# A change to a kernel

A Trainium2 kernel in raw Bass. Each change is traced through the code before it is run; then its result is given, and at the end why.

## The inputs

From the reference program:

~~~python
kernel_name = 'mk_adj_resnorm_d2_adj_r2_9432c3'
~~~

The reference program's inputs, by name, type and shape:

~~~text
x: float32 [5120, 64]
adj: float32 [5120, 5120]
L0_gnn_W_u: float32 [64, 64]
L0_gnn_diag_u: float32 [2048]
L0_gnn_par_u: float32 [2]
L0_gnn_W_i: float32 [64, 64]
L0_gnn_diag_i: float32 [3072]
L0_gnn_par_i: float32 [2]
L0_gnn_ln_gamma: float32 [64]
L0_gnn_ln_beta: float32 [64]
L1_gnn_W: float32 [64, 64]
L1_gnn_b: float32 [64]
~~~

## The kernel

This version passes the check below. Parts that the changes do not touch are left out, as marked.

~~~python
import concourse.bass as bass
from concourse import mybir
from contextlib import ExitStack
N = 5120
F = 64
P = 128
NB = N // P
JW = 512
JB = JW // P
NJ = N // JW
CB = 4
NQ = NB // CB
GB = 8
NG = NB // GB
RES = 2
USERS = 2048 // P
HS = NG * JB
Q32 = 32
NS = 9
UNITS = 2
UQ = 4
SPARE = NB // CB * RES - NS
T_GROUPS = 7
ACT_MOVES = [(a, c) for a in range(4) for c in range(4) if (a + c) % 2]
POOL_MOVES = [(a, c) for a in range(4) for c in range(4) if (a + c) % 2 == 0]
ACT_COPIES = [(a, d) for a in range(4) for d in range(1, 4) if (a + d) % 2]
DVE_COPIES = [(a, d) for a in range(4) for d in range(1, 4) if (a + d) % 2 == 0]
EPS = 1e-5
FIRST_CUTS = ([0, 1, 2, 3, 4, 5], [6, 7, 8, 9])
CUTS = ([0, 1, 2, 3, 8, 9], [4, 5, 6, 7])
WARM = 4
def build(nc, x, adj, W_u, diag_u, par_u, W_i, diag_i, par_i, gamma, beta, W1, b1, out):
    f32 = mybir.dt.float32
    bf16 = mybir.dt.bfloat16
    ALU = mybir.AluOpType
    ACT = mybir.ActivationFunctionType
    AX = mybir.AxisListType.X
    x_rows = x.rearrange("(b p) f -> p b f", p=P)
    out_rows = out.rearrange("(b p) f -> p b f", p=P)
    adj_rows = adj.rearrange("(b p) j -> p b j", p=P)
    ctx = ExitStack()
    with ctx:
        def sb(name, shape, dt=f32):
            return ctx.enter_context(nc.sbuf_tensor(name, shape, dt))
        def sem(name):
            return ctx.enter_context(nc.semaphore(name))
# ... lines 47 to 50 left out
        WB = CB // RES
        X = sb("X", [P, NB, F])
        E = sb("E", [P, NB, F])
        T = [sb(f"T{i}", [P, JB, 4, F]) for i in range(2)]
        before = T[1][:, :, :, :].rearrange("p b d f -> p (b d f)")
        after = T[0][:, :, :, :].rearrange("p b d f -> p (b d f)")
        zeros = before[:, 0:256].bitcast(bf16)
        WM = before[:, 256:256 + 3 * P].rearrange("p (w n) -> p w n", n=P)
        diag = before[0:NB, 640:640 + P]
        W_out = sb("W_out", [P, P])
        Y = [after[:, i * GB * F:(i + 1) * GB * F].rearrange("p (b f) -> p b f", f=F) for i in range(2)]
# ... lines 62 to 66 left out
        spare = [v.rearrange("p (b j) -> p b j", b=CB) for v in eighths]
        turn = [sb(f"turn{i}", [P, JW]) for i in range(2)]
        C = sb("C", [P, GB, F])
# ... lines 70 to 73 left out
        ident = sb("ident", [P, P])
        centre = sb("centre", [P, P])
        pairs = sb("pairs", [P, 2])
        gamma_col = sb("gamma_col", [P, 1])
# ... lines 78 to 81 left out
        beta_b = sb("beta_b", [P, F])
        bias_b = sb("bias_b", [P, F])
# ... lines 84 to 87 left out
        dinv = sb("dinv", [P, NB])
        mask = scale
        rsum = sb("rsum", [P, GB])
        var = sb("var", [P, GB])
        std = sb("std", [P, GB])
# ... lines 93 to 98 left out
        psum = ctx.enter_context(nc.psum_tensor("psum", [P, 8, 512], f32))
        bank = [psum[:, i, :] for i in range(8)]
        acc = psum[:, 0:4, :]
        half = [slice(0, F), slice(F, 2 * F)]
# ... lines 103 to 106 left out
        o_turn = [bank[4 + i][:, 0:JB * F].rearrange("p (b f) -> p b f", f=F) for i in range(2)]
# ... lines 108 to 111 left out
        x_loaded = [sem(f"x_loaded{g}") for g in range(NG)]
        consts_loaded = sem("consts_loaded")
        scales_loaded = sem("scales_loaded")
        weights_loaded = [sem(f"weights_loaded{i}") for i in range(3)]
# ... lines 116 to 123 left out
        spare_loaded = [sem(f"spare_loaded{i}") for i in range(SPARE)]
        chunk_summed = sem("chunk_summed")
        chunk_cut = sem("chunk_cut")
        moved_act = sem("moved_act")
        moved_pool = sem("moved_pool")
        unit_used = sem("unit_used")
        turned_used = sem("turned_used")
        chunk_swept = sem("chunk_swept")
        out_stored = [sem(f"out_stored{i}") for i in range(2)]
        pool_chain = sem("pool_chain")
        weights_zeroed = sem("weights_zeroed")
# ... lines 135 to 151 left out
        h_done = sem("h_done")
# ... lines 153 to 162 left out
        std_h_ready = sem("std_h_ready")
        std_y_ready = sem("std_y_ready")
# ... lines 165 to 170 left out
        oT_ready = sem("oT_ready")
        o_turned = sem("o_turned")
        o_read = sem("o_read")
# ... lines 174 to 179 left out
        finish_chain = sem("finish_chain")
        def feat(v, n=GB):
            return v[:, :].unsqueeze(1).to_broadcast([P, n, F])
        def rows(v, n=GB, f=F):
            return v.unsqueeze(2).to_broadcast([P, n, f])
        def chunk(step, q):
            return slot[(step * NQ + q) % NS]
        def loads_before(i):
            return len(range(i, NJ * NQ, NS))
        def cuts_by(c):
            first, then = FIRST_CUTS if c < NQ else CUTS
            return c // NQ * NQ + (first + then).index(c % NQ) + 1
        def cuts_of(step, qs):
            return max(cuts_by(step * NQ + q) for q in qs)
        def resident(s, q):
            m = q + 1 if s == 0 else q
            if s == 0 or q == 0:
                return spare[m], spare_loaded[m], 1
            i = ((NJ - RES + s) * NQ + q) % NS
            return slot[i][:, :, :], slot_loaded[i], loads_before(i)
        pair = [resident(m % RES, m // RES)[0].rearrange("p b j -> p (b j)").rearrange("p (b j) -> p b j", b=WB)
                for m in range(RES * NQ)]
        block = ctx.enter_context(nc.Block())
        @block.sync
        def _(sp):
            def load(view, landed, q, J):
                sp.dma_start(view, adj_rows[:, q * CB:(q + 1) * CB, J * JW:(J + 1) * JW]).then_inc(landed, 16)
            sp.dma_start(diag[0:USERS, :], diag_u.rearrange("(b p) -> b p", p=P)).then_inc(scales_loaded, 16)
            sp.dma_start(diag[USERS:NB, :], diag_i.rearrange("(b p) -> b p", p=P)).then_inc(scales_loaded, 16)
            sp.dma_start(par[:, 0:2], par_u.unsqueeze(0).to_broadcast([P, 2])).then_inc(scales_loaded, 16)
            sp.dma_start(par[:, 2:4], par_i.unsqueeze(0).to_broadcast([P, 2])).then_inc(scales_loaded, 16)
            for c in range(NJ * NQ):
                if c >= NS:
                    n = c - NS
                    if n % NQ == NQ - 1:
                        sp.wait_ge(t_done, n // NQ + 1)
                    else:
                        sp.wait_ge(chunk_summed, n // NQ * (NQ - 1) + n % NQ + 1)
                    sp.wait_ge(chunk_cut, cuts_by(n))
                load(slot[c % NS][:, :, :], slot_loaded[c % NS], c % NQ, (c // NQ + RES) % NJ)
            for m in range(SPARE):
                if m == 0:
                    sp.wait_ge(moved_act, NJ * len(ACT_MOVES))
                    sp.wait_ge(moved_pool, NJ * len(POOL_MOVES))
                elif m in (2, 5):
                    sp.wait_ge(h_done, 1 if m == 2 else 2)
                elif m == 9:
                    sp.wait_ge(h_done, 3)
                load(spare[m], spare_loaded[m], max(m - 1, 0), 1 if m == 0 else 0)
            for k in range(1, NJ // RES):
                for m in range(RES * NQ):
                    s, q = m % RES, m // RES
                    if k == 1 and q == NQ - 1:
                        sp.wait_ge(acc_done, s + 1)
                    elif k == 1:
                        sp.wait_ge(chunk_swept, m + 1)
                    else:
                        sp.wait_ge(chunk_swept, RES * (NQ - 1) + (k - 2) * RES * NQ + m + 1)
                    sp.dma_start(pair[m], adj_rows[:, m * WB:(m + 1) * WB, k * RES * JW:(k + 1) * RES * JW])\
                      .then_inc(resident(s, q)[1], 16)
        @block.gpsimd
        def _(pool):
            chain = [0]
            def link(ins):
                chain[0] += 1
                ins.then_inc(pool_chain, 1)
                pool.wait_ge(pool_chain, chain[0])
            def put(v, value, pattern, base):
                return nc.gpsimd.affine_select(out=v, in_=v, compare_op=ALU.not_equal, fill=value,
                                               base=base, pattern=pattern, channel_multiplier=1)
            for w in (WM[:, 0, :], WM[:, 2, :], W_out[:, :]):
                nc.gpsimd.memset(w, 0.0).then_inc(weights_zeroed, 1)
            link(nc.gpsimd.memset(ident[:, :], 0.0))
            put(ident[:, :], 1.0, [[-1, P]], 0).then_inc(ident_ready, 1)
            nc.gpsimd.memset(zeros, 0.0).then_inc(zeros_ready, 1)
            link(nc.gpsimd.memset(WM[:, 1, :], 0.0))
            for h in half:
                link(nc.gpsimd.memset(WM[h, 1, h], -1.0 / F))
            put(WM[:, 1, :], 1.0 - 1.0 / F, [[-1, P]], 0).then_inc(centre_ready, 1)
            nc.gpsimd.memset(eps_col[:, :], EPS).then_inc(eps_ready, 1)
            nc.gpsimd.memset(E[:, :, F - 1:F], 1.0).then_inc(ones_ready, 1)
            pool.wait_ge(centre_ready, 1)
            nc.gpsimd.tensor_copy(centre[:, :], WM[:, 1, :]).then_inc(centre_ready, 1)
            link(nc.gpsimd.memset(pairs[:, :], 0.0))
            for i, h in enumerate(half):
                nc.gpsimd.memset(pairs[h, i:i + 1], 1.0).then_inc(pairs_ready, 1)
                pool.wait_ge(pairs_ready, i + 1)
            link(nc.gpsimd.memset(fold[:, :], 0.0))
            link(put(fold[:, :], 1.0, [[-1, F]], 0))
            put(fold[:, :], 1.0, [[-1, F]], -F).then_inc(fold_ready, 1)
            link(nc.gpsimd.memset(fold_t[:, :], 0.0))
            link(nc.gpsimd.memset(fold_t[:, F - 1:F], -1.0))
            for h in range(2):
                link(put(fold_t[:, 0:F - 1], 1.0, [[-1, F - 1]], -h * F))
                link(put(fold_t[:, F - 1:F], 0.0, [[0, 1]], -(h * F + F - 1)))
                put(fold_t[:, F:F + 1], 1.0, [[0, 1]], -(h * F + F - 1)).then_inc(fold_ready, 1)
                pool.wait_ge(fold_ready, 2 + h)
            pool.wait_ge(consts_loaded, 16 * 4)
            for g in range(NG):
                pool.wait_ge(e_ready, g + 1)
                Xg = X[:, g * GB:(g + 1) * GB, :]
                link(nc.gpsimd.tensor_scalar(Xg, Xg, 2.0, None, ALU.mult))
                nc.gpsimd.tensor_tensor(Xg, Xg, feat(beta_b), ALU.add).then_inc(residual_ready, 1)
            pool.wait_ge(residual_ready, NG)
            moves = 0
            for step in range(NJ):
                pool.wait_ge(chunk_cut, cuts_of(step, (8, 9)))
                if step >= 1:
                    pool.wait_ge(turned_used, step)
                for a, c in POOL_MOVES:
                    nc.gpsimd.tensor_copy(turned[c * Q32:(c + 1) * Q32, a, :, :],
                                          cut_last[a * Q32:(a + 1) * Q32, c, :, :]).then_inc(moved_pool, 1)
                    moves += 1
                    pool.wait_ge(moved_pool, moves)
            for g in range(NG):
                Xg = X[:, g * GB:(g + 1) * GB, :]
                pool.wait_ge(rstd_ready, g + 1)
                nc.gpsimd.tensor_tensor(Xg, Xg, rows(rstd_y[:, g, :]), ALU.mult).then_inc(x1_ready, 1)
                pool.wait_ge(x1_ready, g + 1)
        @block.scalar
        def _(act):
            def load_x(g):
                act.dma_start(X[:, g * GB:(g + 1) * GB, :], x_rows[:, g * GB:(g + 1) * GB, :])\
                   .then_inc(x_loaded[g], 16)
            def load_w(i, to, w):
                for r in half:
                    act.dma_start(to[r, r], w).then_inc(weights_loaded[i], 16)
            load_x(0)
            act.wait_ge(weights_zeroed, 3)
            load_w(0, WM[:, 0, :], W_u)
            load_x(1)
            load_w(1, WM[:, 2, :], W_i)
            for g in range(2, NG):
                load_x(g)
            for v, d in ((beta_b, beta), (bias_b, b1)):
                act.dma_start(v[:, :], d.unsqueeze(0).to_broadcast([P, F])).then_inc(consts_loaded, 16)
            for h in half:
                act.dma_start(gamma_col[h, :], gamma.rearrange("(f o) -> f o", o=1)).then_inc(consts_loaded, 16)
            load_w(2, W_out, W1)
            act.wait_ge(eps_ready, 1)
            nc.scalar.activation(std_h[0][:, 0:1], eps_col[:, :], ACT.Sqrt)
            for g in range(NG):
# ... lines 322 to 325 left out
            def spread_T(step):
                act.wait_ge(t_ready, 2 * step + 1)
                for a, d in ACT_COPIES:
                    c = (a + d) % 4
                    nc.scalar.activation(T[step % 2][a * Q32:(a + 1) * Q32, :, d, :],
                                         T[step % 2][c * Q32:(c + 1) * Q32, :, 0, :], ACT.Copy).then_inc(spread_act, 1)
            def move(step):
                act.wait_ge(chunk_cut, cuts_of(step, (8, 9)))
                if step >= 1:
                    act.wait_ge(turned_used, step)
                for a, c in ACT_MOVES:
                    nc.scalar.activation(turned[c * Q32:(c + 1) * Q32, a, :, :],
                                         cut_last[a * Q32:(a + 1) * Q32, c, :, :], ACT.Copy).then_inc(moved_act, 1)
# ... lines 339 to 344 left out
            def h_sums(g):
                if g < NG - 1:
                    return acc[:, :, g * P:(g + 1) * P].rearrange("p a (k r) -> p a k r", r=Q32)
                return bank[4].rearrange("p (a k r) -> p a k r", k=CB, r=Q32)
            def copy_hT(g):
                act.wait_ge(h_done, 2 if g < NG - 1 else 3)
                if g == NG - 1:
                    act.wait_ge(h_turned, 1)
                nc.scalar.activation(hT[g].rearrange("p (k a r) -> p a k r", k=CB, r=Q32), h_sums(g),
                                     ACT.Copy).then_inc(hT_ready, 1)
            def square_h(g):
                if g == NG - 1:
                    act.wait_ge(h_summed, 1)
                nc.scalar.activation(hh[g].rearrange("p (k a r) -> p a k r", k=CB, r=Q32), h_sums(g),
                                     ACT.Square).then_inc(hh_ready, 1)
            def root_h(g):
                act.wait_ge(h_summed, g + 1)
                if g >= 2:
                    act.wait_ge(h_read, g - 1)
                nc.scalar.activation(std_h[g % 2][:, :], sums[:, 0, :], ACT.Sqrt, bias=eps_col[:, 0:1],
                                     scale=1.0 / F).then_inc(std_h_ready, 1)
            def copy_yT(g):
                act.wait_ge(y_turned, g + 1)
                if g >= 1:
                    act.wait_ge(y_summed, g)
                else:
                    act.wait_ge(h_summed, 2)
                nc.scalar.activation(yy, y_turn, ACT.Square).then_inc(yy_ready, 1)
                if g >= 1:
                    act.wait_ge(yw_done, g)
                nc.scalar.activation(xT[1], y_turn, ACT.Copy).then_inc(yT_ready, 1)
            def root_y(g):
                act.wait_ge(y_summed, g + 1)
                if g >= 2:
                    act.wait_ge(rstd_ready, g - 1)
                nc.scalar.activation(std_y[g % 2][:, :], sums[:, 1, :], ACT.Sqrt, bias=eps_col[:, 0:1],
                                     scale=1.0 / F).then_inc(std_y_ready, 1)
            copy_hT(0)
            square_h(0)
            copy_hT(1)
            square_h(1)
            root_h(0)
            for g in (2, 3):
                copy_hT(g)
                square_h(g)
            root_h(1)
            copy_yT(0)
            root_y(0)
            copy_yT(1)
            copy_hT(4)
            square_h(4)
            for g in range(2, NG):
                root_h(g)
                root_y(g - 1)
                copy_yT(g)
            root_y(NG - 1)
            def copy_oT(J):
                if J < RES:
                    act.wait_ge(acc_done, J + 1)
                    act.wait_ge(h_turned, NG)
                else:
                    act.wait_ge(chunk_swept, RES * (NQ - 1) + J // RES * RES * NQ)
                    act.wait_ge(o_turned, J - RES + 1)
                nc.scalar.activation(turn[J % RES][:, :], bank[J % 4][:, :], ACT.Copy).then_inc(oT_ready, 1)
            def finish(J):
                par_ = J % RES
                act.wait_ge(o_centred, J + 1)
                nc.scalar.activation(Y[0][:, JB:2 * JB, :], Y[0][:, 0:JB, :], ACT.Square).then_inc(o_squared, 1)
                act.wait_ge(o_var, J + 1)
                nc.scalar.activation(std[:, 0:JB], var[:, 0:JB], ACT.Sqrt).then_inc(o_root, 1)
                act.wait_ge(out_ready, J + 1)
                act.dma_start(out_rows[:, J * JB:(J + 1) * JB, :], Y[1][:, par_ * JB:(par_ + 1) * JB, :])\
                   .then_inc(out_stored[par_], 16)
            for k in range(NJ // RES):
                for s in range(RES):
                    copy_oT(k * RES + s)
                for s in range(RES):
                    finish(k * RES + s)
            for i in range(2):
                act.wait_ge(out_stored[i], 16 * (NJ // 2))
        @block.vector
        def _(dve):
            chain = [0]
            def link(ins):
                chain[0] += 1
                ins.then_inc(dve_chain, 1)
                dve.wait_ge(dve_chain, chain[0])
# ... lines 432 to 459 left out
            def copy_tT(step):
                dve.wait_ge(t_done, step + 1)
                v.tensor_copy(turn[0][:, :], t_acc[:, :]).then_inc(tT_ready, 1)
            def copy_t(step, i):
                dve.wait_ge(t_turned, step + 1)
                v.tensor_copy(T[i][:, :, 0, :], t_turn[:, :, 0:F]).then_inc(t_ready, 1)
                v.tensor_copy(deg[:, step * JB:(step + 1) * JB], t_turn[:, :, F]).then_inc(t_ready, 1)
                dve.wait_ge(t_ready, 2 * step + 1)
                for a, d in DVE_COPIES:
                    c = (a + d) % 4
                    v.tensor_copy(T[i][a * Q32:(a + 1) * Q32, :, d, :],
                                  T[i][c * Q32:(c + 1) * Q32, :, 0, :]).then_inc(spread_dve, 1)
# ... lines 472 to 487 left out
            def sum_degrees():
                dve.wait_ge(t_ready, 2 * NJ)
                late = RES * JB
                link(v.tensor_scalar(mask[:, late:NB], deg[:, 0:NB - late], 1.0, None, ALU.add))
                link(v.tensor_scalar(mask[:, 0:late], deg[:, NB - late:NB], 1.0, None, ALU.add))
                v.tensor_scalar(dinv[:, :], mask[:, :], 1.2e-38, None, ALU.max).then_inc(dinv_sum, 1)
            def centre_residual(g):
                Xg = X[:, g * GB:(g + 1) * GB, :]
                dve.wait_ge(residual_ready, g + 1)
                link(v.tensor_reduce(rsum[:, :], Xg, AX, ALU.add))
                v.scalar_tensor_tensor(Xg, rows(rsum[:, :]), -1.0 / F, Xg, ALU.mult, ALU.add)\
                 .then_inc(residual_centred, 1)
# ... lines 500 to 521 left out
            def norm_h(g):
                Xg = X[:, g * GB:(g + 1) * GB, :]
                dve.wait_ge(std_h_ready, g + 1)
                link(v.reciprocal(rstd_h[:, :], std_h[g % 2][:, :]))
                dve.wait_ge(h_turned, g + 1)
                if g >= 1:
                    dve.wait_ge(y_ready, g)
                v.tensor_tensor(C[:, :, :], h_turn[g % 2], rows(rstd_h[:, :]), ALU.mult).then_inc(h_read, 1)
                dve.wait_ge(h_read, g + 1)
                v.tensor_tensor(Xg, C[:, :, :], Xg, ALU.add).then_inc(y_ready, 1)
            def norm_y(g):
                dve.wait_ge(std_y_ready, g + 1)
                v.reciprocal(rstd_y[:, g, :], std_y[g % 2][:, :]).then_inc(rstd_ready, 1)
                dve.wait_ge(rstd_ready, g + 1)
                if g >= 1:
                    dve.wait_ge(z_ready, g)
                link(v.tensor_tensor(z_scale[:, :], rstd_y[:, g, :], dinv[:, g * GB:(g + 1) * GB], ALU.mult))
            def make_z(g):
                dve.wait_ge(yw_done, g + 1)
                v.tensor_tensor(E[:, g * GB:(g + 1) * GB, :], yw, rows(z_scale[:, :]), ALU.mult).then_inc(z_ready, 1)
            norm_h(0)
            norm_h(1)
            for g in range(NG):
                norm_y(g)
                make_z(g)
                if g + 2 < NG:
                    norm_h(g + 2)
            def finish(J):
                i = J % RES
                o, sq, r = Y[0][:, 0:JB, :], Y[0][:, JB:2 * JB, :], rstd[:, 0:JB]
                stage = Y[1][:, i * JB:(i + 1) * JB, :]
                blocks = slice(J * JB, (J + 1) * JB)
                def after(n, ins):
                    ins.then_inc(finish_chain, 1)
                    dve.wait_ge(finish_chain, J * 6 + n)
                dve.wait_ge(o_turned, J + 1)
                if J == 0:
                    dve.wait_ge(x1_ready, NG)
                if J >= 1:
                    dve.wait_ge(out_ready, J)
                v.tensor_tensor(o, o_turn[i], E[:, blocks, :], ALU.add).then_inc(o_read, 1)
                dve.wait_ge(o_read, J + 1)
                after(1, v.tensor_tensor(o, o, rows(dinv[:, blocks], JB), ALU.mult))
                after(2, v.tensor_tensor(o, o, feat(bias_b, JB), ALU.add))
                after(3, v.scalar_tensor_tensor(o, o, 0.0, X[:, blocks, :], ALU.max, ALU.add))
                after(4, v.tensor_reduce(rsum[:, 0:JB], o, AX, ALU.add))
                v.scalar_tensor_tensor(o, rows(rsum[:, 0:JB], JB), -1.0 / F, o, ALU.mult, ALU.add)\
                 .then_inc(o_centred, 1)
                dve.wait_ge(o_squared, J + 1)
                after(5, v.tensor_reduce(rsum[:, 0:JB], sq, AX, ALU.add))
                v.tensor_scalar(var[:, 0:JB], rsum[:, 0:JB], 1.0 / F, EPS, ALU.mult, ALU.add).then_inc(o_var, 1)
                dve.wait_ge(o_root, J + 1)
                after(6, v.reciprocal(r, std[:, 0:JB]))
                if J >= RES:
                    dve.wait_ge(out_stored[i], J // RES * 16)
                v.tensor_tensor(stage, o, rows(r, JB), ALU.mult).then_inc(out_ready, 1)
            for J in range(NJ):
                finish(J)
        @block.tensor
        def _(pe):
            mm = nc.tensor.matmul
            def transpose_rows(to, g):
                for i in range(GB // 2):
                    b = g * GB + 2 * i
                    last = nc.tensor.transpose(to[:, i * P:(i + 1) * P],
                                               X[:, b:b + 2, :].rearrange("p b f -> p (b f)"), ident[:, :])
                return last
            def turn_x(g):
                pe.wait_ge(x_loaded[g], 16)
                if g >= 2:
                    pe.wait_ge(xT_ready, g - 1)
                transpose_rows(x_turn[g % 2], g).then_inc(xT_done, 1)
# ... lines 594 to 607 left out
            def sweep(acc, view, b):
                return mm(acc[half[b % 2], :], E[:, b, :], view[:, b % CB, :], start=(b < 2), stop=(b >= NB - 2))
            def first_sums(q):
                pe.wait_ge(e_ready, q * CB // GB + 1)
                pe.wait_ge(slot_loaded[q % NS], (q // NS + 1) * 16)
                for b in range(q * CB, (q + 1) * CB):
                    last = sweep(t_acc, chunk(0, q), b)
                last.then_inc(chunk_summed if q < NQ - 1 else t_done, 1)
# ... lines 616 to 641 left out
            def turn_t(step):
                pe.wait_ge(tT_ready, step + 1)
                for jb in range(JB):
                    last = mm(t_turn[:, jb, :], turn[0][:, jb * P:(jb + 1) * P], fold_t[:, :], start=True, stop=True)
                last.then_inc(t_turned, 1)
            turn_t(0)
            def turn_h(g):
                pe.wait_ge(hT_ready, g + 1)
                if g == 0:
                    pe.wait_ge(gamma_ready, 1)
                if g >= 2:
                    pe.wait_ge(h_read, g - 1)
                for k in range(CB):
                    last = mm(bank[5 + g % 2].rearrange("p (h k f) -> p k h f", h=2, f=F)[:, k],
                              hT[g][:, k * P:(k + 1) * P], centre[:, :], start=True, stop=True)
                last.then_inc(h_turned, 1)
            def sum_h(g):
                pe.wait_ge(hh_ready, g + 1)
                if g == 0:
                    pe.wait_ge(pairs_ready, 2)
                elif g == 1:
                    pe.wait_ge(std_h_ready, 1)
                else:
                    pe.wait_ge(std_y_ready, g - 1)
                for k in range(CB):
                    last = mm(sums[:, 0, :].rearrange("p (h k) -> p k h", k=CB)[:, k], hh[g][:, k * P:(k + 1) * P],
                              pairs[:, :], start=True, stop=True)
                last.then_inc(h_summed, 1)
            def t_pairs(step, lo, hi):
                for p in range(lo, hi):
                    q = p // 2
                    if p % 2 == 0:
                        c = step * NQ + q
                        pe.wait_ge(slot_loaded[c % NS], (c // NS + 1) * 16)
                    for b in (2 * p, 2 * p + 1):
                        last = sweep(t_acc, chunk(step, q), b)
                    if p == HS - 1:
                        last.then_inc(t_done, 1)
                    elif p % 2 == 1:
                        last.then_inc(chunk_summed, 1)
            def h_group(step, u, jb):
                for c in range(4):
                    for a in range(4):
                        rows_a = slice(a * Q32, (a + 1) * Q32)
                        for h in range(2):
                            last = mm(acc[half[h], a, u * 2 * P:(u + 1) * 2 * P], T[step % 2][rows_a, jb, (c - a) % 4, :],
                                      cut[u][rows_a, c, h, :, jb * P:(jb + 1) * P],
                                      start=False, stop=False, skip_group_check=True)
                return last
            def h_last(step, jb):
                for h in range(2):
                    last = mm(bank[4][half[h], :], T[step % 2][:, jb, 0, :], turned[:, :, h, jb * P:(jb + 1) * P],
                              start=False, stop=False, skip_group_check=True)
                return last
            def h_step(step):
                final = step == NJ - 1
                for n in range(UNITS * JB):
                    u, jb = n // JB, n % JB
                    if not final and n < T_GROUPS:
                        t_pairs(step + 1, n * HS // T_GROUPS, (n + 1) * HS // T_GROUPS)
                    if n == 0:
                        pe.wait_ge(t_ready, step * 2 + 2)
                        pe.wait_ge(spread_act, (step + 1) * len(ACT_COPIES))
                        pe.wait_ge(spread_dve, (step + 1) * len(DVE_COPIES))
                    if jb == 0:
                        pe.wait_ge(chunk_cut, cuts_of(step, range(u * UQ, (u + 1) * UQ)))
                    last = h_group(step, u, jb)
                    if jb == JB - 1:
                        last.then_inc(unit_used if not final else h_done, 1)
                if not final:
                    turn_t(step + 1)
                    pe.wait_ge(moved_act, (step + 1) * len(ACT_MOVES))
                    pe.wait_ge(moved_pool, (step + 1) * len(POOL_MOVES))
                    for jb in range(JB):
                        last = h_last(step, jb)
                    last.then_inc(turned_used, 1)
            for step in range(NJ):
                h_step(step)
            def turn_y(g):
                pe.wait_ge(y_ready, g + 1)
                if g == 0:
                    pe.wait_ge(hT_ready, NG - 1)
                    pe.wait_ge(hh_ready, NG - 1)
                else:
                    pe.wait_ge(yT_ready, g)
                transpose_rows(y_turn, g).then_inc(y_turned, 1)
            def sum_y(g):
                pe.wait_ge(yy_ready, g + 1)
                if g == 0:
                    pe.wait_ge(std_h_ready, 2)
                else:
                    pe.wait_ge(std_h_ready, g + 2 if g < NG - 1 else NG)
                    pe.wait_ge(std_y_ready, g)
                for i in range(GB // 2):
                    last = mm(sums[:, 1, 2 * i:2 * i + 2], yy[:, i * P:(i + 1) * P], pairs[:, :], start=True, stop=True)
                last.then_inc(y_summed, 1)
            def project_y(g):
                pe.wait_ge(yT_ready, g + 1)
                if g == 0:
                    pe.wait_ge(weights_loaded[2], 16 * 2)
                else:
                    pe.wait_ge(z_ready, g)
                for i in range(GB // 2):
                    last = mm(bank[2][:, i * P:(i + 1) * P], xT[1][:, i * P:(i + 1) * P], W_out[:, :],
                              start=True, stop=True)
                last.then_inc(yw_done, 1)
            def out_sweep(s, q):
                view, landed, loads = resident(s, q)
                pe.wait_ge(landed, loads * 16)
                for b in range(q * CB, (q + 1) * CB):
                    last = sweep(bank[s], view, b)
                last.then_inc(chunk_swept if q < NQ - 1 else acc_done, 1)
            def pair_sweep(k, m):
                landed, loads = resident(m % RES, m // RES)[1:]
                pe.wait_ge(landed, (loads + k) * 16)
                for s in range(RES):
                    for b in range(m * WB, (m + 1) * WB):
                        last = mm(bank[(k * RES + s) % 4][half[b % 2], :], E[:, b, :],
                                  pair[m][:, b % WB, s * JW:(s + 1) * JW], start=(b < 2), stop=(b >= NB - 2))
                last.then_inc(chunk_swept, 1)
            def turn_o(J):
                pe.wait_ge(oT_ready, J + 1)
                if J >= RES:
                    pe.wait_ge(o_read, J - RES + 1)
                for jb in range(JB):
                    last = mm(o_turn[J % RES][:, jb, :], turn[J % RES][:, jb * P:(jb + 1) * P], fold[:, :],
                              start=True, stop=True)
                last.then_inc(o_turned, 1)
            def first_round(q):
                pe.wait_ge(z_ready, q * CB // GB + 1)
                for s in range(RES):
                    out_sweep(s, q)
            def last_products(jbs):
                for jb in jbs:
                    last = h_last(NJ - 1, jb)
                return last
            turn_h(0)
            sum_h(0)
            turn_h(1)
            sum_h(1)
            pe.wait_ge(moved_act, NJ * len(ACT_MOVES))
            pe.wait_ge(moved_pool, NJ * len(POOL_MOVES))
            last_products((0, 1))
            turn_y(0)
            last_products((2, 3)).then_inc(h_done, 1)
            sum_y(0)
            project_y(0)
            turn_y(1)
            first_round(0)
            turn_h(2)
            sum_h(2)
            sum_y(1)
            project_y(1)
            first_round(1)
            turn_y(2)
            turn_h(3)
            sum_h(3)
            first_round(2)
            sum_y(2)
            project_y(2)
            first_round(3)
            turn_y(3)
            turn_h(4)
            sum_h(4)
            first_round(4)
            sum_y(3)
            project_y(3)
            first_round(5)
# ... lines 810 to 815 left out
            for k in range(1, NJ // RES):
                if k >= 2:
                    pe.wait_ge(oT_ready, (k - 1) * RES)
                for m in range(RES * NQ):
                    pair_sweep(k, m)
                    if m == 1:
                        for s in range(RES):
                            turn_o((k - 1) * RES + s)
            for s in range(RES):
                turn_o(NJ - RES + s)
_INS = ['x', 'adj', 'L0_gnn_W_u', 'L0_gnn_diag_u', 'L0_gnn_par_u', 'L0_gnn_W_i', 'L0_gnn_diag_i',
        'L0_gnn_par_i', 'L0_gnn_ln_gamma', 'L0_gnn_ln_beta', 'L1_gnn_W', 'L1_gnn_b']
def kernel(**inputs):
    import numpy as _np
    import concourse.bacc as _bacc
    from concourse import mybir as _mybir
    from concourse.bass_utils import run_bass_kernel_spmd as _run
    nc = _bacc.Bacc("TRN2", target_bir_lowering=False, num_devices=1)
    arrays, args = {}, []
    for name in _INS:
        a = _np.ascontiguousarray(inputs[name])
        arrays[f"in_{name}_dram"] = a
        args.append(nc.dram_tensor(f"in_{name}_dram", a.shape, _mybir.dt.from_np(a.dtype), kind="ExternalInput").ap())
    args.append(nc.dram_tensor("out_dram", (N, F), _mybir.dt.float32, kind="ExternalOutput").ap())
    build(nc, *args)
    r = _run(nc, [arrays], core_ids=[0])
    return r.results[0]["out_dram"]
~~~

## The check

Each version is built for the chip and then run in the instruction-level simulator with its race detector on. The run must end, and the outputs must be finite and agree with the reference within bounds. A version can fail by a data race, a semaphore race, a deadlock, NaN or inf, wrong values, a read of memory that it has not written, or a refusal by the build. The simulator fills memory that was never written with NaN and refuses most reads of bytes that still belong to an earlier tile.

## Change 1, to the kernel above

~~~diff
--- before.py
+++ after.py
@@ -20,7 +20,7 @@
 UNITS = 2
 UQ = 4
 SPARE = NB // CB * RES - NS
-T_GROUPS = 7
+T_ROUNDS = 4
 ACT_MOVES = [(a, c) for a in range(4) for c in range(4) if (a + c) % 2]
 POOL_MOVES = [(a, c) for a in range(4) for c in range(4) if (a + c) % 2 == 0]
 ACT_COPIES = [(a, d) for a in range(4) for d in range(1, 4) if (a + d) % 2]
@@ -29,6 +29,8 @@
 FIRST_CUTS = ([0, 1, 2, 3, 4, 5], [6, 7, 8, 9])
 CUTS = ([0, 1, 2, 3, 8, 9], [4, 5, 6, 7])
 WARM = 4
+LATE = 6
+TAIL = (NJ // RES - 1, RES * NQ - 4)
 def build(nc, x, adj, W_u, diag_u, par_u, W_i, diag_i, par_i, gamma, beta, W1, b1, out):
     f32 = mybir.dt.float32
     bf16 = mybir.dt.bfloat16
@@ -199,15 +201,23 @@
             return slot[i][:, :, :], slot_loaded[i], loads_before(i)
         pair = [resident(m % RES, m // RES)[0].rearrange("p b j -> p (b j)").rearrange("p (b j) -> p b j", b=WB)
                 for m in range(RES * NQ)]
+        def tail_part(m):
+            i = m - TAIL[1]
+            return NQ - 2 + i % 2, NJ - RES + i // 2
         block = ctx.enter_context(nc.Block())
         @block.sync
         def _(sp):
             def load(view, landed, q, J):
                 sp.dma_start(view, adj_rows[:, q * CB:(q + 1) * CB, J * JW:(J + 1) * JW]).then_inc(landed, 16)
+            def load_x(g):
+                sp.dma_start(X[:, g * GB:(g + 1) * GB, :], x_rows[:, g * GB:(g + 1) * GB, :])\
+                  .then_inc(x_loaded[g], 16)
+            load_x(0)
             sp.dma_start(diag[0:USERS, :], diag_u.rearrange("(b p) -> b p", p=P)).then_inc(scales_loaded, 16)
             sp.dma_start(diag[USERS:NB, :], diag_i.rearrange("(b p) -> b p", p=P)).then_inc(scales_loaded, 16)
             sp.dma_start(par[:, 0:2], par_u.unsqueeze(0).to_broadcast([P, 2])).then_inc(scales_loaded, 16)
             sp.dma_start(par[:, 2:4], par_i.unsqueeze(0).to_broadcast([P, 2])).then_inc(scales_loaded, 16)
+            load_x(1)
             for c in range(NJ * NQ):
                 if c >= NS:
                     n = c - NS
@@ -217,26 +227,42 @@
                         sp.wait_ge(chunk_summed, n // NQ * (NQ - 1) + n % NQ + 1)
                     sp.wait_ge(chunk_cut, cuts_by(n))
                 load(slot[c % NS][:, :, :], slot_loaded[c % NS], c % NQ, (c // NQ + RES) % NJ)
-            for m in range(SPARE):
+                if c + 2 < NG:
+                    load_x(c + 2)
+                if c == NS - 1:
+                    for v, d in ((beta_b, beta), (bias_b, b1)):
+                        sp.dma_start(v[:, :], d.unsqueeze(0).to_broadcast([P, F])).then_inc(consts_loaded, 16)
+                    for h in half:
+                        sp.dma_start(gamma_col[h, :], gamma.rearrange("(f o) -> f o", o=1)).then_inc(consts_loaded, 16)
+                        sp.dma_start(W_out[h, h], W1).then_inc(weights_loaded[2], 16)
+            def load_spare(m):
+                load(spare[m], spare_loaded[m], max(m - 1, 0), 1 if m == 0 else 0)
+            for m in range(SPARE - 2):
                 if m == 0:
                     sp.wait_ge(moved_act, NJ * len(ACT_MOVES))
                     sp.wait_ge(moved_pool, NJ * len(POOL_MOVES))
                 elif m in (2, 5):
                     sp.wait_ge(h_done, 1 if m == 2 else 2)
-                elif m == 9:
-                    sp.wait_ge(h_done, 3)
-                load(spare[m], spare_loaded[m], max(m - 1, 0), 1 if m == 0 else 0)
+                load_spare(m)
             for k in range(1, NJ // RES):
                 for m in range(RES * NQ):
                     s, q = m % RES, m // RES
+                    if k == 1 and m == LATE:
+                        sp.wait_ge(h_done, 3)
+                        load_spare(SPARE - 2)
+                        load_spare(SPARE - 1)
                     if k == 1 and q == NQ - 1:
                         sp.wait_ge(acc_done, s + 1)
                     elif k == 1:
                         sp.wait_ge(chunk_swept, m + 1)
                     else:
                         sp.wait_ge(chunk_swept, RES * (NQ - 1) + (k - 2) * RES * NQ + m + 1)
-                    sp.dma_start(pair[m], adj_rows[:, m * WB:(m + 1) * WB, k * RES * JW:(k + 1) * RES * JW])\
-                      .then_inc(resident(s, q)[1], 16)
+                    view, landed, _ = resident(s, q)
+                    if (k, m) >= TAIL:
+                        load(view, landed, *tail_part(m))
+                    else:
+                        sp.dma_start(pair[m], adj_rows[:, m * WB:(m + 1) * WB, k * RES * JW:(k + 1) * RES * JW])\
+                          .then_inc(landed, 16)
         @block.gpsimd
         def _(pool):
             chain = [0]
@@ -298,24 +324,12 @@
                 pool.wait_ge(x1_ready, g + 1)
         @block.scalar
         def _(act):
-            def load_x(g):
-                act.dma_start(X[:, g * GB:(g + 1) * GB, :], x_rows[:, g * GB:(g + 1) * GB, :])\
-                   .then_inc(x_loaded[g], 16)
             def load_w(i, to, w):
                 for r in half:
                     act.dma_start(to[r, r], w).then_inc(weights_loaded[i], 16)
-            load_x(0)
             act.wait_ge(weights_zeroed, 3)
             load_w(0, WM[:, 0, :], W_u)
-            load_x(1)
             load_w(1, WM[:, 2, :], W_i)
-            for g in range(2, NG):
-                load_x(g)
-            for v, d in ((beta_b, beta), (bias_b, b1)):
-                act.dma_start(v[:, :], d.unsqueeze(0).to_broadcast([P, F])).then_inc(consts_loaded, 16)
-            for h in half:
-                act.dma_start(gamma_col[h, :], gamma.rearrange("(f o) -> f o", o=1)).then_inc(consts_loaded, 16)
-            load_w(2, W_out, W1)
             act.wait_ge(eps_ready, 1)
             nc.scalar.activation(std_h[0][:, 0:1], eps_col[:, :], ACT.Sqrt)
             for g in range(NG):
@@ -379,11 +393,11 @@
                     act.wait_ge(rstd_ready, g - 1)
                 nc.scalar.activation(std_y[g % 2][:, :], sums[:, 1, :], ACT.Sqrt, bias=eps_col[:, 0:1],
                                      scale=1.0 / F).then_inc(std_y_ready, 1)
+            square_h(0)
             copy_hT(0)
-            square_h(0)
             copy_hT(1)
+            root_h(0)
             square_h(1)
-            root_h(0)
             for g in (2, 3):
                 copy_hT(g)
                 square_h(g)
@@ -391,19 +405,24 @@
             copy_yT(0)
             root_y(0)
             copy_yT(1)
+            root_y(1)
+            root_h(2)
             copy_hT(4)
             square_h(4)
-            for g in range(2, NG):
-                root_h(g)
-                root_y(g - 1)
-                copy_yT(g)
-            root_y(NG - 1)
+            copy_yT(2)
+            root_y(2)
+            root_h(3)
+            copy_yT(3)
+            root_h(4)
+            root_y(3)
+            copy_yT(4)
+            root_y(4)
             def copy_oT(J):
                 if J < RES:
                     act.wait_ge(acc_done, J + 1)
                     act.wait_ge(h_turned, NG)
                 else:
-                    act.wait_ge(chunk_swept, RES * (NQ - 1) + J // RES * RES * NQ)
+                    act.wait_ge(chunk_swept, RES * (NQ - 1) + J // RES * RES * NQ - (2 if J == NJ - RES else 0))
                     act.wait_ge(o_turned, J - RES + 1)
                 nc.scalar.activation(turn[J % RES][:, :], bank[J % 4][:, :], ACT.Copy).then_inc(oT_ready, 1)
             def finish(J):
@@ -415,11 +434,14 @@
                 act.wait_ge(out_ready, J + 1)
                 act.dma_start(out_rows[:, J * JB:(J + 1) * JB, :], Y[1][:, par_ * JB:(par_ + 1) * JB, :])\
                    .then_inc(out_stored[par_], 16)
-            for k in range(NJ // RES):
+            for k in range(NJ // RES - 1):
                 for s in range(RES):
                     copy_oT(k * RES + s)
                 for s in range(RES):
                     finish(k * RES + s)
+            for J in range(NJ - RES, NJ):
+                copy_oT(J)
+                finish(J)
             for i in range(2):
                 act.wait_ge(out_stored[i], 16 * (NJ // 2))
         @block.vector
@@ -539,13 +561,19 @@
             def make_z(g):
                 dve.wait_ge(yw_done, g + 1)
                 v.tensor_tensor(E[:, g * GB:(g + 1) * GB, :], yw, rows(z_scale[:, :]), ALU.mult).then_inc(z_ready, 1)
+            def make_group(g):
+                norm_y(g)
+                make_z(g)
             norm_h(0)
             norm_h(1)
-            for g in range(NG):
-                norm_y(g)
-                make_z(g)
-                if g + 2 < NG:
-                    norm_h(g + 2)
+            make_group(0)
+            make_group(1)
+            norm_h(2)
+            make_group(2)
+            norm_h(3)
+            norm_h(4)
+            make_group(3)
+            make_group(4)
             def finish(J):
                 i = J % RES
                 o, sq, r = Y[0][:, 0:JB, :], Y[0][:, JB:2 * JB, :], rstd[:, 0:JB]
@@ -553,25 +581,24 @@
                 blocks = slice(J * JB, (J + 1) * JB)
                 def after(n, ins):
                     ins.then_inc(finish_chain, 1)
-                    dve.wait_ge(finish_chain, J * 6 + n)
+                    dve.wait_ge(finish_chain, J * 5 + n)
                 dve.wait_ge(o_turned, J + 1)
                 if J == 0:
                     dve.wait_ge(x1_ready, NG)
                 if J >= 1:
                     dve.wait_ge(out_ready, J)
-                v.tensor_tensor(o, o_turn[i], E[:, blocks, :], ALU.add).then_inc(o_read, 1)
+                v.tensor_tensor(o, o_turn[i], rows(dinv[:, blocks], JB), ALU.mult).then_inc(o_read, 1)
                 dve.wait_ge(o_read, J + 1)
-                after(1, v.tensor_tensor(o, o, rows(dinv[:, blocks], JB), ALU.mult))
-                after(2, v.tensor_tensor(o, o, feat(bias_b, JB), ALU.add))
-                after(3, v.scalar_tensor_tensor(o, o, 0.0, X[:, blocks, :], ALU.max, ALU.add))
-                after(4, v.tensor_reduce(rsum[:, 0:JB], o, AX, ALU.add))
+                after(1, v.tensor_tensor(o, o, feat(bias_b, JB), ALU.add))
+                after(2, v.scalar_tensor_tensor(o, o, 0.0, X[:, blocks, :], ALU.max, ALU.add))
+                after(3, v.tensor_reduce(rsum[:, 0:JB], o, AX, ALU.add))
                 v.scalar_tensor_tensor(o, rows(rsum[:, 0:JB], JB), -1.0 / F, o, ALU.mult, ALU.add)\
                  .then_inc(o_centred, 1)
                 dve.wait_ge(o_squared, J + 1)
-                after(5, v.tensor_reduce(rsum[:, 0:JB], sq, AX, ALU.add))
+                after(4, v.tensor_reduce(rsum[:, 0:JB], sq, AX, ALU.add))
                 v.tensor_scalar(var[:, 0:JB], rsum[:, 0:JB], 1.0 / F, EPS, ALU.mult, ALU.add).then_inc(o_var, 1)
                 dve.wait_ge(o_root, J + 1)
-                after(6, v.reciprocal(r, std[:, 0:JB]))
+                after(5, v.reciprocal(r, std[:, 0:JB]))
                 if J >= RES:
                     dve.wait_ge(out_stored[i], J // RES * 16)
                 v.tensor_tensor(stage, o, rows(r, JB), ALU.mult).then_inc(out_ready, 1)
@@ -655,18 +682,20 @@
                     last = mm(bank[5 + g % 2].rearrange("p (h k f) -> p k h f", h=2, f=F)[:, k],
                               hT[g][:, k * P:(k + 1) * P], centre[:, :], start=True, stop=True)
                 last.then_inc(h_turned, 1)
+            read = {"h": 0, "y": 0, "last": "h"}
+            def wait_sums_read():
+                pe.wait_ge(std_h_ready if read["last"] == "h" else std_y_ready, read[read["last"]])
             def sum_h(g):
                 pe.wait_ge(hh_ready, g + 1)
                 if g == 0:
                     pe.wait_ge(pairs_ready, 2)
-                elif g == 1:
-                    pe.wait_ge(std_h_ready, 1)
                 else:
-                    pe.wait_ge(std_y_ready, g - 1)
+                    wait_sums_read()
                 for k in range(CB):
                     last = mm(sums[:, 0, :].rearrange("p (h k) -> p k h", k=CB)[:, k], hh[g][:, k * P:(k + 1) * P],
                               pairs[:, :], start=True, stop=True)
                 last.then_inc(h_summed, 1)
+                read.update(h=g + 1, last="h")
             def t_pairs(step, lo, hi):
                 for p in range(lo, hi):
                     q = p // 2
@@ -695,18 +724,19 @@
                 return last
             def h_step(step):
                 final = step == NJ - 1
-                for n in range(UNITS * JB):
-                    u, jb = n // JB, n % JB
-                    if not final and n < T_GROUPS:
-                        t_pairs(step + 1, n * HS // T_GROUPS, (n + 1) * HS // T_GROUPS)
+                for n in range(T_ROUNDS):
+                    u, jb = n * UNITS // T_ROUNDS, n * UNITS * JB // T_ROUNDS % JB
+                    if not final:
+                        t_pairs(step + 1, n * HS // T_ROUNDS, (n + 1) * HS // T_ROUNDS)
                     if n == 0:
                         pe.wait_ge(t_ready, step * 2 + 2)
                         pe.wait_ge(spread_act, (step + 1) * len(ACT_COPIES))
                         pe.wait_ge(spread_dve, (step + 1) * len(DVE_COPIES))
                     if jb == 0:
                         pe.wait_ge(chunk_cut, cuts_of(step, range(u * UQ, (u + 1) * UQ)))
-                    last = h_group(step, u, jb)
-                    if jb == JB - 1:
+                    for i in range(UNITS * JB // T_ROUNDS):
+                        last = h_group(step, u, jb + i)
+                    if jb + i == JB - 1:
                         last.then_inc(unit_used if not final else h_done, 1)
                 if not final:
                     turn_t(step + 1)
@@ -727,14 +757,11 @@
                 transpose_rows(y_turn, g).then_inc(y_turned, 1)
             def sum_y(g):
                 pe.wait_ge(yy_ready, g + 1)
-                if g == 0:
-                    pe.wait_ge(std_h_ready, 2)
-                else:
-                    pe.wait_ge(std_h_ready, g + 2 if g < NG - 1 else NG)
-                    pe.wait_ge(std_y_ready, g)
+                wait_sums_read()
                 for i in range(GB // 2):
                     last = mm(sums[:, 1, 2 * i:2 * i + 2], yy[:, i * P:(i + 1) * P], pairs[:, :], start=True, stop=True)
                 last.then_inc(y_summed, 1)
+                read.update(y=g + 1, last="y")
             def project_y(g):
                 pe.wait_ge(yT_ready, g + 1)
                 if g == 0:
@@ -759,13 +786,21 @@
                         last = mm(bank[(k * RES + s) % 4][half[b % 2], :], E[:, b, :],
                                   pair[m][:, b % WB, s * JW:(s + 1) * JW], start=(b < 2), stop=(b >= NB - 2))
                 last.then_inc(chunk_swept, 1)
+            def tail_sweep(m):
+                view, landed, loads = resident(m % RES, m // RES)
+                q, J = tail_part(m)
+                pe.wait_ge(landed, (loads + NJ // RES - 1) * 16)
+                for b in range(q * CB, (q + 1) * CB):
+                    last = sweep(bank[J % 4], view, b)
+                last.then_inc(chunk_swept, 1)
             def turn_o(J):
-                pe.wait_ge(oT_ready, J + 1)
                 if J >= RES:
                     pe.wait_ge(o_read, J - RES + 1)
+                mm(bank[4 + J % RES][:, 0:JB * F], ident[:, :], E[:, J * JB:(J + 1) * JB, :], start=True, stop=False)
+                pe.wait_ge(oT_ready, J + 1)
                 for jb in range(JB):
                     last = mm(o_turn[J % RES][:, jb, :], turn[J % RES][:, jb * P:(jb + 1) * P], fold[:, :],
-                              start=True, stop=True)
+                              start=False, stop=jb == JB - 1, skip_group_check=True)
                 last.then_inc(o_turned, 1)
             def first_round(q):
                 pe.wait_ge(z_ready, q * CB // GB + 1)
@@ -775,35 +810,34 @@
                 for jb in jbs:
                     last = h_last(NJ - 1, jb)
                 return last
+            sum_h(0)
             turn_h(0)
-            sum_h(0)
             turn_h(1)
             sum_h(1)
-            pe.wait_ge(moved_act, NJ * len(ACT_MOVES))
-            pe.wait_ge(moved_pool, NJ * len(POOL_MOVES))
-            last_products((0, 1))
             turn_y(0)
-            last_products((2, 3)).then_inc(h_done, 1)
             sum_y(0)
             project_y(0)
             turn_y(1)
             first_round(0)
-            turn_h(2)
-            sum_h(2)
             sum_y(1)
             project_y(1)
             first_round(1)
+            turn_h(2)
+            sum_h(2)
+            first_round(2)
+            pe.wait_ge(moved_act, NJ * len(ACT_MOVES))
+            pe.wait_ge(moved_pool, NJ * len(POOL_MOVES))
+            last_products(range(JB)).then_inc(h_done, 1)
             turn_y(2)
+            first_round(3)
+            sum_y(2)
+            project_y(2)
             turn_h(3)
             sum_h(3)
-            first_round(2)
-            sum_y(2)
-            project_y(2)
-            first_round(3)
+            first_round(4)
             turn_y(3)
             turn_h(4)
             sum_h(4)
-            first_round(4)
             sum_y(3)
             project_y(3)
             first_round(5)
@@ -817,12 +851,16 @@
                 if k >= 2:
                     pe.wait_ge(oT_ready, (k - 1) * RES)
                 for m in range(RES * NQ):
-                    pair_sweep(k, m)
+                    if (k, m) < TAIL:
+                        pair_sweep(k, m)
+                    else:
+                        tail_sweep(m)
                     if m == 1:
                         for s in range(RES):
                             turn_o((k - 1) * RES + s)
-            for s in range(RES):
-                turn_o(NJ - RES + s)
+                    if (k, m) == (TAIL[0], TAIL[1] + 1):
+                        turn_o(NJ - RES)
+            turn_o(NJ - 1)
 _INS = ['x', 'adj', 'L0_gnn_W_u', 'L0_gnn_diag_u', 'L0_gnn_par_u', 'L0_gnn_W_i', 'L0_gnn_diag_i',
         'L0_gnn_par_i', 'L0_gnn_ln_gamma', 'L0_gnn_ln_beta', 'L1_gnn_W', 'L1_gnn_b']
 def kernel(**inputs):
~~~

### Trace

1. Hunks in order.
 - Constants: `T_GROUPS = 7` becomes `T_ROUNDS = 4`; `LATE = 6` and `TAIL = (4, 16)` are new.
 - `tail_part` maps m=16..19 to (q, J).
 - Sync: takes over the X, `beta_b`, `bias_b`, `gamma_col` and `W_out` loads; spare 9 and 10 load at k=1, m=6; tail loads replace the last four pair loads.
 - Scalar: those loads go; the order of squares, copies and roots changes; `copy_oT(8)` waits for 2 fewer; the last two J are interleaved.
 - Vector: group order; `finish` loses the E add, 5 links per J.
 - Tensor: `wait_sums_read`, four rounds in `h_step`, `tail_sweep`, identity matmul in `turn_o`, `last_products` after `first_round(2)`.

2. Load counts. `consts_loaded` gets 2 + 2 DMAs, 64, matching `pool.wait_ge(consts_loaded, 16 * 4)`. `weights_loaded[2]` gets 32, matching `pe.wait_ge(weights_loaded[2], 16 * 2)`. The X loads land at start, after par, and at c=0,1,2, all before the first wait at c=9. X has no earlier writer in the printed code. No deadlock here.

3. Does the moved `W_out` load keep its order after the zeroing? Pool writes it: `for w in (WM[:, 0, :], WM[:, 2, :], W_out[:, :]): nc.gpsimd.memset(w, 0.0).then_inc(weights_zeroed, 1)`. The removed `load_w(2, W_out, W1)` stood on the scalar queue after `act.wait_ge(weights_zeroed, 3)`. Now sync issues `sp.dma_start(W_out[h, h], W1)` when `c == NS - 1`, c=8. Sync's waits before that: the four scale loads, `load_x(0)` and `load_x(1)` have none; the chunk loop waits only under `if c >= NS`, c=9 onward. So sync reaches c=8 having waited for nothing, and `weights_zeroed` is waited on only by scalar.
 The memset covers W_out[0:128, 0:128]; the DMAs write [0:64, 0:64] and [64:128, 64:128]. The bytes overlap, both sides write, and no semaphore path connects Pool to sync. That about twenty DMAs were issued earlier on sync is timing, not order; engines have separate instruction streams and synchronise only by semaphores, as the Trainium skill's architecture page (The Big Picture) says. This is an unordered write-write pair.

4. `h_step` rounds. n=0..3 gives u=0,0,1,1 and jb=0,2,0,2; groups jb, jb+1. The increment comes at jb=2, i=1. Pairs are 0-5, 5-10, 10-15, 15-20. Chunk q=9 of step+1 reuses the slot of that step's chunk 0, so it needs that chunk cut. If its cut reuses unit 0, that unit was used at n=1, before the n=3 sums. `cut_chunk` is left out, but nothing printed blocks.

5. The `sums` bank: each sum waits for the root of the preceding sum. sum_h(1): std_h 1, and scalar runs `root_h(0)` before `square_h(1)`. sum_y(0): std_h 2. sum_y(1): std_y 1. sum_h(2): std_y 2, with `root_y(1)` before. sum_y(2): std_h 3. sum_h(3): std_y 3. sum_h(4): std_h 4. sum_y(3): std_h 5, with `root_h(4)` before `root_y(3)`. Every printed wait has its root earlier on scalar.

6. Cycle through the late `last_products`. Scalar reaches `copy_hT(4)` after `root_h(2)`, which needs h_summed 3, given before `first_round(2)`. `first_round(2)` needs z_ready 2, from `make_group(1)`, and spare 3. Then h_done reaches 3. Sync at k=1, m=0..5 needs chunk_swept up to 6, reached by `first_round(2)`; then h_done 3; spare 9 and 10 are needed only at q=8 and 9. Vector's `norm_h(3)` needs std_h 4 from `root_h(3)`, after `root_y(2)`; PE has issued sum_y(2) and sum_h(3). No cycle. Lines 810 to 815 are left out. The aliases of hT, hh and yy are left out too.

7. Tail. m=16: (8,8); 17: (9,8); 18: (8,9); 19: (9,9). Together they cover blocks 32..39 for both J, as the pair sweeps did. Buffers are `resident(0,8)`, `(1,8)`, `(0,9)`, `(1,9)`; the wait `(loads + 4) * 16` matches loads + k at k=4. Banks J%4 are 0 and 1, as in `pair_sweep`. After m=17 chunk_swept is 18 + 60 + 18 = 96, and `copy_oT(8)` waits 18 + 80 - 2 = 96. Scalar reads bank 0; the sweeps m=18 and 19 write bank 1. `copy_oT(9)` waits 98, the total.

8. `turn_o`. The identity matmul writes bank[4 + J%2] columns 0..255 before `oT_ready`. For J=0, bank 4 was last read by `copy_hT(4)` and `square_h(4)`; `turn_h(4)` and `sum_h(4)` waited on those counts. For J=1, bank 5's last reader is `norm_h(4)`, before y_ready 5, which `turn_y(4)` waits for if it is in the hidden lines. For J>=2, `o_read` guards. start=True clears the whole bank's bits and sets those 256 columns; the fold matmuls with start=False then add, as the Trainium skill's PSUM page describes. Operands are fp32 SBUF, 256 output columns, one bank. The sum (o + E) * dinv is kept.

9. `finish`: five `after` links per J match `J * 5 + n`. DVE finish(8) waits o_turned 9, given after m=17; scalar finish(8) precedes copy_oT(9), and PE's turn_o(9) waits oT_ready 10 afterwards. Closed.

10. Weighing: arithmetic, banks and counts hold where printed. The `W_out` pair in step 3 is unordered on every schedule in the happens-before sense, whichever write lands first, and it comes early. If the DMA happens to land last, values would be right, so a detector is what reports it. Forecast: a data race on `W_out`.

Verdict before the run: it fails with a data race (chance of passing: 8 in 100).

### Result

The version failed with a data race.

~~~text
RaceCondition: Single-core race (core 0)
WRITE(W_out) without proper synchronization with prior op WRITE(W_out) which is Pool instruction #7, but this WRITE is only synchronized with Pool instructions through #4. The current op is SDMA packets on HWDGE queue of SP (qSPDynamicHW) engines 0,1,2,3,4,5,6,7,8,9,10,11,12,13,14,15 (#21 on engine 0).
Prior Instruction I-529 :  PL Memset out=[dt.float32@W_out_set:[[128, 128], [1, 128]]] mode=Const constant=0  update:S[weights_zeroed]++1
Current Instruction I-73 :  SP DMACopy out=[dt.float32@W_out_set:[[128, 64], [1, 64]]] in=[dt.float32@in_L1_gnn_W_dram_set:[[64, 64], [1, 64]]] queue=qSPDynamicHW mode=Copy oob_is_err=True cce_op=AluOpType.bypass single_packet=False ant_dge_precooked=False  update:S[weights_loaded2]+=16
~~~

## Why change 1 failed

Another version passed the same check. Against the failing version:

~~~diff
--- before.py
+++ after.py
@@ -230,6 +230,7 @@
                 if c + 2 < NG:
                     load_x(c + 2)
                 if c == NS - 1:
+                    sp.wait_ge(weights_zeroed, 3)
                     for v, d in ((beta_b, beta), (bias_b, b1)):
                         sp.dma_start(v[:, :], d.unsqueeze(0).to_broadcast([P, F])).then_inc(consts_loaded, 16)
                     for h in half:
@@ -367,6 +368,7 @@
                 nc.scalar.activation(hT[g].rearrange("p (k a r) -> p a k r", k=CB, r=Q32), h_sums(g),
                                      ACT.Copy).then_inc(hT_ready, 1)
             def square_h(g):
+                act.wait_ge(h_done, 2 if g < NG - 1 else 3)
                 if g == NG - 1:
                     act.wait_ge(h_summed, 1)
                 nc.scalar.activation(hh[g].rearrange("p (k a r) -> p a k r", k=CB, r=Q32), h_sums(g),
@@ -796,11 +798,11 @@
             def turn_o(J):
                 if J >= RES:
                     pe.wait_ge(o_read, J - RES + 1)
-                mm(bank[4 + J % RES][:, 0:JB * F], ident[:, :], E[:, J * JB:(J + 1) * JB, :], start=True, stop=False)
+                mm(bank[4 + J % RES][:, 0:JB * F], ident[:, :], E[:, J * JB:(J + 1) * JB, :], start=True, stop=True)
                 pe.wait_ge(oT_ready, J + 1)
                 for jb in range(JB):
                     last = mm(o_turn[J % RES][:, jb, :], turn[J % RES][:, jb * P:(jb + 1) * P], fold[:, :],
-                              start=False, stop=jb == JB - 1, skip_group_check=True)
+                              start=False, stop=True, skip_group_check=True)
                 last.then_inc(o_turned, 1)
             def first_round(q):
                 pe.wait_ge(z_ready, q * CB // GB + 1)
~~~

The message names two writes of `W_out` that nothing orders. Pool clears it with the third of the memsets `for w in (WM[:, 0, :], WM[:, 2, :], W_out[:, :])`, each adding 1 to `weights_zeroed`: this is I-529, Pool instruction #7. The change issues `sp.dma_start(W_out[h, h], W1)` on sync at `c == NS - 1`, that is c=8; one of its two DMAs is I-73. The destination [0:64, 0:64] or [64:128, 64:128] lies inside the memset's 128 by 128. Sync's first wait stands under `if c >= NS`, c=9, so nothing before the DMA covers #7; the message says sync is ordered only through #4. In the passing kernel `load_w(2, W_out, W1)` stood on the scalar queue behind `act.wait_ge(weights_zeroed, 3)`.

The repair puts `sp.wait_ge(weights_zeroed, 3)` before those loads. The count 3 is met only after all three memsets complete, so it cures the order and does not just silence the check.

The rule comes from the message and from the Trainium skill's big-picture page: engines run their own streams and meet only through semaphores. On a chip a late memset would wipe the weights. The DMAs queued ahead make that unlikely but do not forbid it (not run).

The trace in hindsight. The forecast was right, by the right cause: step 3 decided it, with the loop counts and the missing wait as the message shows. The other counts recompute as written.

Step 10 is false in "arithmetic, banks and counts hold where printed". `square_h(0)` now runs before `copy_hT(0)`, whose `act.wait_ge(h_done, 2 if g < NG - 1 else 3)` used to come first; no printed wait then orders the read of `acc` after the `h_group` matmuls of `h_step(9)`. Likely a second race, met later; not run alone. Step 1 listed the reordering; step 5 traced only its roots, and no later step traced the swap of `square_h(0)` and `copy_hT(0)`. The passing version gives `square_h` its own wait for `h_done`. It also changes the `stop` flags of the matmuls in `turn_o`, which step 8 did not weigh; no run shown tells whether the old flags were a fault.

Steps 4, 6 and 8 leaned on left-out lines; the passing version shows no deadlock there.

To carry over. When a DMA moves to another engine's queue, list every wait that preceded it on the old queue and find each that ordered it after another access to the same buffer, or its equivalent, on the new one, the wait for a memset of the same buffer above all. When two calls on one engine swap places, check which of them held the wait for both.
